# A change to a kernel

A Trainium2 kernel in raw Bass. Each change is traced through the code before it is run; then its result is given, and at the end why.

## The inputs

From the reference program:

~~~python
kernel_name = 'mk_audio_tower_d2_tok_audfeat512_r4_c8bde2'
~~~

The reference program's inputs, by name, type and shape:

~~~text
x: float32 [16, 750, 64]
L0_tok_W: float32 [128, 320]
L0_tok_b: float32 [128]
L0_tok_gamma: float32 [128]
L0_tok_beta: float32 [128]
L0_attn_Wg: float32 [384, 128]
L0_attn_bg: float32 [384]
L0_attn_Wlr: float32 [1, 128]
L0_attn_blr: float32 [1]
L0_attn_Wo: float32 [128, 128]
L0_attn_bo: float32 [128]
L0_ffn_gate_weight: float32 [128, 16]
L0_ffn_w1: float32 [16, 128, 128]
L0_ffn_b1: float32 [16, 128]
L0_ffn_w2: float32 [16, 128, 128]
L0_ffn_b2: float32 [16, 128]
L1_attn_video_embeds: float32 [64, 12, 128]
L1_attn_ln1_g: float32 [128]
L1_attn_ln1_b: float32 [128]
L1_attn_Wq: float32 [128, 128]
L1_attn_bq: float32 [128]
L1_attn_Wk: float32 [128, 128]
L1_attn_bk: float32 [128]
L1_attn_Wv: float32 [128, 128]
L1_attn_bv: float32 [128]
L1_attn_Wo: float32 [128, 128]
L1_attn_bo: float32 [128]
L1_attn_Wl: float32 [128, 128]
L1_attn_bl: float32 [128]
L1_attn_ln2_g: float32 [128]
L1_attn_ln2_b: float32 [128]
L1_attn_ln3_g: float32 [128]
L1_attn_ln3_b: float32 [128]
L1_ffn_gate_w: float32 [128, 8]
L1_ffn_gate_b: float32 [8]
L1_ffn_w1: float32 [8, 128, 256]
L1_ffn_b1: float32 [8, 256]
L1_ffn_w2: float32 [8, 256, 128]
L1_ffn_b2: float32 [8, 128]
~~~

## The kernel

This version passes the check below. Parts that the changes do not touch are left out, as marked.

~~~python
from contextlib import ExitStack
import numpy as np
import concourse.bass as bass
from concourse import mybir
ALU = mybir.AluOpType
ACT = mybir.ActivationFunctionType
F32 = mybir.dt.float32
BF16 = mybir.dt.bfloat16
AX_X = mybir.AxisListType.X
P = 128
B = 16
T_IN = 750
CTX = 5
T = T_IN - CTX + 1
C = 128
NC = 6
LAST = T - (NC - 1) * P
TP = NC * P
NCH = B * NC
PAIRS = B // 2
HALF_T = T // 2
GC = 3
GW = GC * P
# ... lines 24 to 26 left out
E0 = 16
CAP = T // E0 * 2
E1 = 8
NV = 64
FR = 12
NFREE = (384, T - 384)
EPS = 1e-5
def rows(c):
# ... lines 35 to 49 stand in the diff
        bst = sb("bst", [P, 2 * B, 6])
        bmv = sb("bmv", [P, 2])
        bsc = sb("bsc", [P, 4])
        xw = k.h[:].rearrange("p b c d -> p (b c d)")[:, 0:B * T_IN].rearrange("p (b t) -> p b t", t=T_IN)
        x_in = [sem(f"x_in{q}") for q in range(4)]
        w_in, rest_in = k.w_in, k.rest_in
        conv_ps, conv_relu, stats = sem("conv_ps"), sem("conv_relu"), sem("conv_stats")
        bn_chain, bn_sqrt = sem("bn_chain"), sem("bn_sqrt")
        yn_ready, tr_ps, h_stored, pads = sem("yn_ready"), sem("tr_ps"), sem("h_stored"), sem("pads")
        counted, zeroed = sem("c_counted"), sem("b2_zeroed")
        qb = B // 4
        with nc.Block() as block:
            @block.sync
            def _(sp):
                for ap, dram in k.first_loads:
                    sp.dma_start(ap, dram).then_inc(w_in, 16)
                for q in range(4):
                    s = slice(q * qb, (q + 1) * qb)
                    sp.dma_start(xw[0:64, s, :], k.xT[:, s, :]).then_inc(x_in[q], 16)
# ... lines 69 to 75 left out
            def _(pool):
                pool.wait_ge(w_in, 16 * len(k.first_loads))
                nc.gpsimd.tensor_copy(k.identb[:, :], k.ident[:, :])
                nc.gpsimd.memset(k.b2_0[:], 0.0).then_inc(zeroed, 1)
                nc.gpsimd.memset(k.b2_1[:], 0.0).then_inc(zeroed, 1)
# ... lines 81 to 132 left out
        with nc.Block() as block:
            @block.sync
            def _(sp):
                sp.wait_ge(rest_in, 16 * (len(k.rest_loads) + len(k.zeroed_loads)))
            @block.gpsimd
            def _(pool):
                nc.gpsimd.memset(k.h[96:128, :, NC - 1, :], 0.0).then_inc(pads, 1)
            @block.vector
            def _(dve):
                def stats(b):
                    dve.wait_ge(h_stored, b + 3)
                    for c in range(NC):
                        last = nc.vector.bn_stats(k.st[:, b * NC + c, :], k.h[:, b, c, :])
                    last.then_inc(counted, 1)
# ... lines 147 to 168 left out
            def _(act):
                act.sem_inc(h_stored, 2)
                act.wait_ge(pads, 1)
                with act.Fori(0, PAIRS) as i:
                    for par in range(2):
# ... lines 174 to 176 left out
                        nc.scalar.activation(k.h[:, b, 0:NC - 1, :],
                                             k.psf[:, o:o + 5 * P].rearrange("p (c d) -> p c d", d=P), ACT.Copy)
# ... lines 179 to 185 stand in the diff
        chain, rooted = k.norm_chain, k.norm_rooted
# ... lines 187 to 192 stand in the diff
                def link(ins):
                    n[0] += 1
                    ins.then_inc(chain, 1)
                    dve.wait_ge(chain, chain0 + n[0])
# ... lines 197 to 219 left out
            def _(act):
                act.wait_ge(chain, chain0 + 7)
                nc.scalar.activation(tmp[:, 2, :], tmp[:, 1, :], ACT.Sqrt, bias=k.eps[:, 0:1]).then_inc(rooted, 1)
                if twice:
                    act.wait_ge(chain, chain0 + 10)
                    nc.scalar.activation(tmp[:, 2, :], tmp[:, 3, :], ACT.Sqrt, bias=k.eps[:, 0:1]).then_inc(rooted, 1)
# ... lines 226 to 229 left out
class NormTranspose:
    def __init__(self, nc, k, tag, sb, sem):
        self.nc, self.k = nc, k
        self.xl = sb(tag + "xl", [P, 4, GC, P])
        self.xT = sb(tag + "xT", [P, 2, TP])
        self.normed, self.turned, self.moved = sem(tag + "normed"), sem(tag + "turned"), sem(tag + "moved")
    def norm(self, i, g, src):
        for j in range(GC):
            c = (g % 2) * GC + j
            at = i * (2 * NC) + ((g // 2) * NC + c)
            last = self.nc.vector.tensor_scalar(
                self.xl[:, g, j, :], src[:, i * 2 + g // 2, c, :], self.k.mean[:, bass.ds(at, 1)],
                self.k.rstd[:, bass.ds(at, 1)], ALU.subtract, ALU.mult)
        last.then_inc(self.normed, 1)
# ... lines 244 to 246 left out
    def next_pair(self, dve, i, src):
        for g in range(4):
            dve.wait_ge(self.turned, i * 4 + (g + 1))
            self.norm(i + 1, g, src)
    def turn(self, pe, i, g, bank):
        pe.wait_ge(self.normed, i * 4 + (g + 1))
# ... lines 253 to 255 left out
        last.then_inc(self.turned, 1)
# ... lines 257 to 259 left out
    def move(self, act, i, g, bank, scale=None, bias=None):
        act.wait_ge(self.turned, i * 4 + (g + 1))
        out = self.xT[:, g // 2, (g % 2) * GW:(g % 2 + 1) * GW]
        if scale is None:
            ins = self.nc.scalar.activation(out, self.k.ps[:, bank, 0:GW], ACT.Copy)
        else:
            ins = self.nc.scalar.activation(out, self.k.ps[:, bank, 0:GW], ACT.Identity, scale=scale, bias=bias)
        ins.then_inc(self.moved, 1)
    def scalar(self, act, i):
# ... lines 269 to 275 stand in the diff
        xT = sb("d_xT", [P, 2, 2, TP])
        kvl = sb("kvl", [P, 2, 12, 2 * C + 1])
# ... lines 278 to 293 left out
        normed, turned, moved = sem("d_normed"), sem("d_turned"), sem("d_moved")
        kv_ps, kv_ready, squared, rooted, rk_ready = (sem(x) for x in ("kv_ps", "kv_ready", "k_sq", "k_root", "rk_ready"))
        kh_ready, kT_ps, kT_ready, gram_ps, reset = (sem(x) for x in ("kh_ready", "kT_ps", "kT_ready", "gram_ps", "d_reset"))
        near, w_ps, w_ready, x_ps, d_ready, t_ps, dt_ready = (
# ... lines 298 to 300 left out
        kvs_ready, pt_ps, pt_ready, m_ps, m_ready, bb_ready, y_ps, yb_ready, h_ready, counted = (
# ... lines 302 to 328 left out
        with nc.Block() as block:
            @block.vector
            def _(dve):
                def norm(i, g):
                    for j in range(GC):
                        c = (g % 2) * GC + j
                        at = i * (2 * NC) + ((g // 2) * NC + c)
                        last = nc.vector.tensor_scalar(
                            xl[:, g, j, :], k.h[:, i * 2 + g // 2, c, :], k.mean[:, bass.ds(at, 1)],
                            k.rstd[:, bass.ds(at, 1)], ALU.subtract, ALU.mult)
                    last.then_inc(normed, 1)
# ... lines 340 to 394 left out
                def stats(i, par):
                    dve.wait_ge(h_ready, i * 4 + (2 * par + 2 + 4))
                    for c in range(NC):
                        at = i * (2 * NC) + (par * NC + c)
                        last = nc.vector.bn_stats(k.st[:, at, :], k.h[:, i * 2 + par, c, :])
                    last.then_inc(counted, 1)
# ... lines 401 to 454 left out
            def _(pool):
                pool.sem_inc(h_ready, 4)
                with pool.Fori(0, PAIRS) as i:
                    for g in range(4):
                        b, c0 = i * 2 + g // 2, (g % 2) * GC
                        pool.wait_ge(yb_ready, i * 4 + (g + 5))
                        nc.gpsimd.tensor_tensor(k.h[:, b, c0:c0 + GC, :], k.h[:, b, c0:c0 + GC, :], yb[:, g],
                                                ALU.add).then_inc(h_ready, 1)
# ... lines 463 to 530 left out
            def _(pe):
# ... lines 532 to 593 left out
                def body(i, p, before_last, last_pair):
# ... lines 595 to 632 left out
                    for g in range(4):
# ... lines 634 to 641 left out
                        last.then_inc(y_ps, 1)
# ... lines 643 to 646 left out
                        for x in PLACES[c][where]:
                            front(0, 0, c, x)
# ... lines 649 to 680 stand in the diff
                nc.vector.tensor_reduce(zs[:, 0, :], z[:], AX_X, ALU.max).then_inc(chain, 1)
                dve.wait_ge(chain, 1)
                nc.vector.tensor_tensor(z[:], z[:], zs[:, 0, :, None].to_broadcast([P, NCH, E0]),
                                        ALU.subtract).then_inc(chain, 1)
                dve.wait_ge(expd, 1)
                nc.vector.tensor_reduce(zs[:, 1, :], z[:], AX_X, ALU.add).then_inc(chain, 1)
# ... lines 687 to 720 stand in the diff
                with act.Fori(0, PAIRS) as i:
                    nt.scalar(act, i)
                    act.wait_ge(lg_ps, i + 1)
                    nc.scalar.activation(z[:, bass.ds(i * 12, 12), :],
                                         k.ps[:, 4, 0:12 * E0].rearrange("p (m e) -> p m e", e=E0),
                                         ACT.Copy).then_inc(lg_free, 1)
                act.wait_ge(chain, 2)
                nc.scalar.activation(z[:], z[:], ACT.Exp).then_inc(expd, 1)
# ... lines 729 to 742 stand in the diff
                    nt.tensor(pe, i)
                    pe.wait_ge(lg_free, i + 1)
                    for m in range(12):
                        if m % GC == 0:
                            pe.wait_ge(nt.moved, i * 4 + (m // GC + 1))
                        par, c = m // NC, m % NC
# ... lines 749 to 804 stand in the diff
def split_weights(nc, pool, w1, room):
    w1h, w1l, w_split = room
    nc.gpsimd.tensor_copy(w1h[:], w1[:]).then_inc(w_split, 1)
    pool.wait_ge(w_split, 1)
    nc.gpsimd.tensor_tensor(w1l[:], w1[:], w1h[:].bitcast(F32), ALU.subtract).then_inc(w_split, 1)
def expert_block(nc, k, tag, sb, sem, nt, gb, experts, fh, func, w1, b1, w2, gate):
# ... lines 811 to 814 left out
    normed, full, free = sem(tag + "normed"), sem(tag + "full"), sem(tag + "free")
# ... lines 816 to 833 left out
    with nc.Block() as block:
# ... lines 835 to 837 left out
            def norm(i, g):
                for j in range(GC):
                    c = (g % 2) * GC + j
                    col = i * (2 * NC) + ((g // 2) * NC + c)
                    last = nc.vector.tensor_scalar(
                        nt.xl[:, g, j, :], k.h[:, i * 2 + g // 2, c, :], k.mean[:, bass.ds(col, 1)],
                        k.rstd[:, bass.ds(col, 1)], ALU.subtract, ALU.mult)
                last.then_inc(normed, 1)
# ... lines 846 to 907 left out
        def _(pe):
# ... lines 909 to 947 left out
            turn(0, 1, 1)
# ... lines 949 to 955 stand in the diff
        r1 = sb("vr1", [P, NC])
# ... lines 957 to 960 left out
        stats, rooted, chain, normed = sem("v_stats"), sem("v_root"), sem("v_chain"), sem("v_normed")
        vt_ps, vt_ready, k_ps, v_ps, zero, laid, vd_ready = (
            sem(x) for x in ("vt_ps", "vt_ready", "vk_ps", "vv_ps", "v_zero", "v_laid", "vd_ready"))
        with nc.Block() as block:
            @block.gpsimd
            def _(pool):
                nc.gpsimd.memset(k.Kbd, 0.0).then_inc(zero, 1)
                nc.gpsimd.memset(k.Vbd, 0.0).then_inc(zero, 1)
                pool.wait_ge(vt_ready, 1)
                src = vT[:].rearrange("p (v a) -> p v a", a=NV)
                nc.gpsimd.tensor_copy(vD[:, :, 0, :], src)
                nc.gpsimd.tensor_copy(vD[:, :, 1, :], src).then_inc(vd_ready, 1)
# ... lines 973 to 1003 left out
            def _(act):
                act.wait_ge(stats, 2 * NC)
                nc.scalar.activation(r1[:, :], mv[:, :, 1], ACT.Sqrt, bias=k.eps[:, 0:1]).then_inc(rooted, 1)
                act.wait_ge(vt_ps, 1)
                nc.scalar.activation(vT[:, :], k.psf[:, 0:NC * P], ACT.Identity, scale=k.g1[:, 0:1],
                                     bias=k.b1n[:, 0:1]).then_inc(vt_ready, 1)
            @block.tensor
            def _(pe):
                for c in range(NC):
                    pe.wait_ge(normed, c + 1)
# ... lines 1014 to 1020 left out
                for v in range(FR):
                    last = nc.tensor.matmul(k.ps[:, 4 + v // 4, (v % 4) * C:(v % 4 + 1) * C],
                                            vD[:, v].rearrange("p h a -> p (h a)"), k.wv[:, :], start=True, stop=True)
# ... lines 1024 to 1030 stand in the diff
        nm = sb("nm", [P, 2, P], BF16)
        eb = sb("eb", [P, 3, FR, P])
# ... lines 1033 to 1042 left out
        counted = sem("ao_counted")
# ... lines 1044 to 1062 left out
        with nc.Block() as block:
# ... lines 1064 to 1132 left out
            def _(pe):
# ... lines 1134 to 1137 left out
                def step(i, j, past, last_pair):
# ... lines 1139 to 1167 left out
                    if past >= 3:
# ... lines 1169 to 1174 left out
                        if now:
                            pe.wait_ge(nt.moved, now[0] * 4 + (now[1] + 1))
# ... lines 1177 to 1188 left out
                for g in range(2):
                    nt.turn(pe, 0, g, 6 + g)
                for g in range(2):
# ... lines 1192 to 1198 stand in the diff
        oT = sb("oT", [P, 4, GC, P])
        bsum = sb("bsum", [P, C])
        normed, normed_v, timed, scaled, ot_ps, ot_ready, l_ps, z1, counted = (
            sem(x) for x in ("on_normed", "on_normed_v", "on_timed", "on_scaled", "ot_ps", "ot_ready", "lin_ps", "z1",
                             "z_counted"))
        def wait_normed(eng, i, g):
            eng.wait_ge(normed_v if g >= 2 else normed, i * 2 + (g % 2 + 1))
        def bc(row):
            return row[:, None, :].to_broadcast([P, GC, P])
        with nc.Block() as block:
# ... lines 1209 to 1267 left out
            def _(act):
                def norm(i, g):
                    for j in range(GC):
                        at = i * (2 * NC) + (g * GC + j)
                        last = nc.scalar.activation(
                            ol[:, g, j, :], k.big[:, i * 2 + g // 2, (g % 2) * GC + j, :], ACT.Identity,
                            scale=k.rstd[:, bass.ds(at, 1)], bias=k.mean[:, bass.ds(at, 1)])
                    last.then_inc(normed, 1)
                def body(i, last_pair):
                    for g in range(4):
                        act.wait_ge(ot_ps, i * 4 + (g + 1))
                        nc.scalar.activation(oT[:, g].rearrange("p c t -> p (c t)"), k.ps[:, g, 0:GW],
                                             ACT.Identity, scale=k.g2c[:, 0:1], bias=k.b2c[:, 0:1]).then_inc(ot_ready, 1)
                    if not last_pair:
                        for g in range(2):
                            act.wait_ge(timed, i * 4 + (g + 1))
                            norm(i + 1, g)
                for g in range(2):
# ... lines 1286 to 1292 stand in the diff
            sem(x) for x in ("an_normed", "an_timed", "an_scaled", "an_biased", "an_added", "an_counted"))
        def bc(row):
            return row[:, None, :].to_broadcast([P, GC, P])
        with nc.Block() as block:
            @block.vector
            def _(dve):
                def body(i, last_pair):
                    for g in range(4):
                        b, c0 = i * 2 + g // 2, (g % 2) * GC
                        hh = k.h[:, b, c0:c0 + GC, :]
                        dve.wait_ge(scaled, i * 4 + (g + 1))
                        if g >= 2:
                            nc.vector.tensor_tensor(ol[:, g], ol[:, g], bc(k.b3n), ALU.add).then_inc(biased, 1)
                            dve.wait_ge(biased, i * 2 + (g - 1))
                        nc.vector.tensor_tensor(hh, hh, ol[:, g], ALU.add).then_inc(added, 1)
# ... lines 1308 to 1316 left out
            def _(act):
                def norm(i, g):
                    for j in range(GC):
                        at = i * (2 * NC) + (g * GC + j)
                        last = nc.scalar.activation(
                            ol[:, g, j, :], k.big[:, i * 2 + g // 2, (g % 2) * GC + j, :], ACT.Identity,
                            scale=k.rstd[:, bass.ds(at, 1)], bias=k.mean[:, bass.ds(at, 1)])
                    last.then_inc(normed, 1)
# ... lines 1325 to 1333 left out
            def _(pool):
                with pool.Fori(0, PAIRS) as i:
                    for g in range(4):
                        pool.wait_ge(normed, i * 4 + (g + 1))
                        if g >= 2:
                            nc.gpsimd.tensor_tensor(ol[:, g], ol[:, g], bc(k.g3), ALU.mult).then_inc(scaled, 1)
                        else:
                            nc.gpsimd.tensor_tensor(ol[:, g], ol[:, g], bc(k.g3), ALU.mult).then_inc(timed, 1)
# ... lines 1342 to 1348 stand in the diff
        l2 = sb("l2", [P, NCH, E1])
        oh = sb("oh", [P, 2, NCH, E1])
# ... lines 1351 to 1356 left out
        lg_ps, biased, chain, expd, wt_ps, wt_ready = (
# ... lines 1358 to 1360 left out
        halves = split_room("e1_", sb, sem, 2 * E1)
        with nc.Block() as block:
            @block.gpsimd
            def _(pool):
                split_weights(nc, pool, k.w1_1, halves)
# ... lines 1366 to 1408 left out
            def _(act):
                with act.Fori(0, PAIRS) as i:
                    nt.scalar(act, i)
                act.wait_ge(chain, 12)
                nc.scalar.activation(mx[:, 0, :], pm[:], ACT.Exp).then_inc(expd, 1)
                act.wait_ge(wt_ps, 1)
                nc.scalar.activation(wT[:].rearrange("p c t -> p (c t)"), k.psf[:, 0:NC * P], ACT.Copy).then_inc(wt_ready, 1)
                act.wait_ge(wt_ready, 1)
# ... lines 1417 to 1435 left out
        b2_ps, b2_added, stored = sem("b2b_ps"), sem("b2b_added"), k.stored
# ... lines 1437 to 1449 left out
            def _(dve):
                for c in range(NC):
                    n = rows(c)
                    for s in range(4):
                        q = c * 4 + s
                        dve.wait_ge(b2_ps, q + 1)
                        hh = k.h[0:n, s * 4:(s + 1) * 4, c, :]
                        nc.vector.tensor_tensor(hh, hh, k.ps[0:n, q % 8, :].rearrange("p (b d) -> p b d", d=C),
                                                ALU.add).then_inc(b2_added, 1)
            @block.sync
            def _(sp):
                for c in range(NC):
                    sp.wait_ge(b2_added, 4 * (c + 1))
                    store_chunk(sp, k, c).then_inc(stored, 16)
                sp.wait_ge(stored, 16 * NC)
# ... lines 1465 to 1469 left out
def audio_tower(nc, a, out):
    k = Ctx()
    with ExitStack() as ctx:
        def sb(name, shape, dt=F32):
            return ctx.enter_context(nc.sbuf_tensor(name, shape, dt))
        k.out = out
        k.xT = a["xT"]
        k.ps = ctx.enter_context(nc.psum_tensor("banks", [P, 8, 512], F32))[:]
        k.psf = k.ps.rearrange("p b n -> p (b n)")
# ... lines 1479 to 1481 left out
        k.st = sb("st", [P, NCH, 6])
        k.eps = sb("eps", [P, 1])
        k.w_in = ctx.enter_context(nc.semaphore("w_in"))
        k.rest_in = ctx.enter_context(nc.semaphore("rest_in"))
        k.stored = ctx.enter_context(nc.semaphore("stored"))
# ... lines 1487 to 1492 stand in the diff
            group.append((t[:], dram))
            return t
        cw = a["L0_tok_WT"]
        k.wc01 = load("wc01", [P, C], cw[0:128, :], first)
        k.wc23 = load("wc23", [P, C], cw[128:256, :], first)
        k.wc4 = load("wc4", [64, C], cw[256:320, :], first)
        def col(name, src, group=rest):
            return load(name, [P, 1], a[src].rearrange("(p a) -> p a", a=1), group)
        def row(name, src, lo=0, n=C):
# ... lines 1502 to 1505 left out
        k.ident = load("ident", [P, P], a["ident"], first)
# ... lines 1507 to 1517 left out
        rest.append((k.wqb[:, C:], a["L0_attn_bg"][0:C].rearrange("(p a) -> p a", a=1)))
        k.wo0 = load("wo0", [P, C], a["L0_attn_WoT"])
        k.bo0 = row("bo0", "L0_attn_bo")
        k.gate0 = load("gate0", [P, E0], a["L0_ffn_gate_weight"])
# ... lines 1522 to 1528 stand in the diff
        k.wk = load("wk", [P, C], a["L1_attn_WkT"])
        k.wv = load("wv", [P, C], a["L1_attn_WvT"])
        k.wo1 = load("wo1", [P, C], a["L1_attn_WoT"])
        k.wl = load("wl", [P, C], a["L1_attn_WlT"])
# ... lines 1533 to 1545 left out
        k.gate1 = load("gate1", [P, E1], a["L1_ffn_gate_w"])
        k.gate_b = row("gate_b", "L1_ffn_gate_b", 0, E1)
# ... lines 1548 to 1557 stand in the diff
        norm_phase(nc, k, "n1")
        expert_choice_phase(nc, k)
# ... lines 1560 to 1571 left out
def shape_constants():
    t = np.arange(P)
    masks = []
    for s in (1,) + LEVELS:
        same = (t[:, None] // (2 * s)) == (t[None, :] // (2 * s))
        lower = same & (t[:, None] % (2 * s) >= s)
        masks.append(lower[:, t % (2 * s) < s].astype(np.float32))
    cmask = np.ascontiguousarray(np.stack(masks, axis=1))
    return {
        "ident": np.eye(P, dtype=np.float32),
# ... lines 1582 to 1587 stand in the diff
    from concourse.bass_utils import run_bass_kernel_spmd
    x = {n: np.asarray(v) for n, v in inputs.items()}
# ... lines 1590 to 1620 left out
~~~

## The check

Each version is built for the chip and then run in the instruction-level simulator with its race detector on. The run must end, and the outputs must be finite and agree with the reference within bounds. A version can fail by a data race, a semaphore race, a deadlock, NaN or inf, wrong values, a read of memory that it has not written, or a refusal by the build. The simulator fills memory that was never written with NaN and refuses most reads of bytes that still belong to an earlier tile.

## Change 1, to the kernel above

~~~diff
--- before.py
+++ after.py
@@ -35,15 +35,22 @@
     return P if c < NC - 1 else LAST
 class Ctx:
     pass
-def phase_scope(nc):
+def phase_scope(nc, k):
     stack = ExitStack()
+    taken = []
+    stack.callback(lambda: k.stale.extend(taken))
     def sb(name, shape, dt=F32):
         return stack.enter_context(nc.sbuf_tensor(name, shape, dt))
     def sem(name):
-        return stack.enter_context(nc.semaphore(name))
+        taken.append(stack.enter_context(nc.semaphore(name)))
+        return taken[-1]
     return stack, sb, sem
+def clear_stale(sp, k):
+    for s in k.stale:
+        sp.sem_clear(s)
+    k.stale.clear()
 def conv_phase(nc, k):
-    stack, sb, sem = phase_scope(nc)
+    stack, sb, sem = phase_scope(nc, k)
     with stack:
         yT = sb("yT", [P, B, T])
         yn = sb("yn", [P, 2, TP])
@@ -179,7 +186,7 @@
                         nc.scalar.activation(k.h[0:LAST, b, NC - 1, :],
                                              k.psf[0:LAST, o + 5 * P:o + 6 * P], ACT.Copy).then_inc(h_stored, 1)
 def norm_phase(nc, k, tag, twice=False, shift=False):
-    stack, sb, sem = phase_scope(nc)
+    stack, sb, sem = phase_scope(nc, k)
     with stack:
         st = k.st
         tmp = sb(tag + "tmp", [P, 4, NCH])
@@ -187,6 +194,9 @@
         chain0, rooted0 = k.norm_past
         k.norm_past = (chain0 + (12 if twice else 9 if shift else 8), rooted0 + (2 if twice else 1))
         with nc.Block() as block:
+            @block.sync
+            def _(sp):
+                clear_stale(sp, k)
             @block.vector
             def _(dve):
                 n = [0]
@@ -269,7 +279,7 @@
         for g in range(4):
             self.move(act, i, g, g)
 def delta_phase(nc, k):
-    stack, sb, sem = phase_scope(nc)
+    stack, sb, sem = phase_scope(nc, k)
     with stack:
         xl = sb("d_xl", [P, 4, GC, P])
         yb = xl
@@ -649,32 +659,107 @@
                 levels(0)
                 all_pairs(pe, body)
 def expert_choice_phase(nc, k):
-    stack, sb, sem = phase_scope(nc)
+    stack, sb, sem = phase_scope(nc, k)
     with stack:
+        HB = B // 2
+        LIST = E0 * HB * CAP
+        TILES = LIST // P
+        GROUPS = 2 * TILES // 4
+        assert LIST % (4 * P) == 0 and (HB * CAP) % 32 == 0
+        RING = 16
+        ADDS = 6
+        rounds = (CAP + 7) // 8
         nt = NormTranspose(nc, k, "r_", sb, sem)
         aff = sb("aff", [P, NC, B * E0])
         z = sb("z", [P, NCH, E0])
         zs = sb("zs", [P, 3, NCH])
         AF = sb("AF", [P, 2, T])
         work = sb("work", [P, 2, T])
-        top = sb("top", [P, 2, 8])
-        G = sb("G", [P, 2, T])
-        Gt = sb("Gt", [P, NC, B * E0])
-        gb = sb("gb", [P, 2, TP])
+        places = sb("places", [P, rounds * 8], mybir.dt.uint32)
+        pack = sb("pack", [P, 2, 2, rounds * 8])
+        listed = sb("listed", [TILES, 2, P])
+        rowf = sb("rowf", [P, TILES])
+        rowu = sb("rowu", [P, 2 * TILES], mybir.dt.uint32)
+        gates = sb("gates", [P, 2 * TILES])
+        xg = sb("xg", [P, RING, C])
+        xgT = sb("xgT", [P, 2, 4 * P])
+        hid = sb("hid", [P, 2, 4 * P])
+        ys = sb("ys", [P, RING, C])
         lg_ps, lg_free, chain, expd = (sem(x) for x in ("lg_ps", "lg_free", "sm_chain", "sm_exp"))
-        tk = [sem("topk0"), sem("topk1")]
-        af_ps, af_ready, g_ready, gt_ps, gt_ready = (
-            sem(x) for x in ("af_ps", "af_ready", "g_ready", "gt_ps", "gt_ready"))
-        halves = split_room("e0_", sb, sem, E0)
+        af_ps, af_ready, picked, packed = (sem(x) for x in ("af_ps", "af_ready", "picked", "packed"))
+        kept = [sem(f"xs_kept{g}") for g in range(4)]
+        h_kept, listed_out, listed_in = sem("h_kept"), [sem("lo0"), sem("lo1")], [sem("li0"), sem("li1")]
+        row_ps, row_moved, row_ready = sem("row_ps"), sem("row_moved"), sem("row_ready")
+        got = [sem(f"got{s}") for s in range(RING)]
+        put = [[sem(f"put{hf}_{s}") for s in range(ADDS)] for hf in range(2)]
+        t_ps, t_moved, hid_ps, hid_ready, y_ps, y_ready = (
+            sem(x) for x in ("g_t_ps", "g_t_moved", "g_hid_ps", "g_hid_ready", "g_y_ps", "g_y_ready"))
+        h_back, counted = [sem("h_back0"), sem("h_back1")], sem("g_counted")
+        xs_b = k.xs.rearrange("(b t) d -> b t d", t=T)
+        hs_b = k.hs.rearrange("(b t) d -> b t d", t=T)
+        def segments(lo, hi):
+            out = []
+            while lo < hi:
+                e = lo // (HB * CAP)
+                end = min(hi, (e + 1) * HB * CAP)
+                out.append((lo, end, e % E0))
+                lo = end
+            return out
+        def tile_parts(t):
+            out = []
+            for lo, hi, e in segments(t * P, (t + 1) * P):
+                lo, hi = lo - t * P, hi - t * P
+                if lo == 32 and hi > 64:
+                    out += [(32, 64, e), (64, hi, e)]
+                else:
+                    out.append((lo, hi, e))
+            return out
+        def put_of(t):
+            return put[t // TILES][t % TILES % ADDS]
+        def put_done(eng, t):
+            eng.wait_ge(put_of(t), 16 * (t % TILES // ADDS + 1))
         with nc.Block() as block:
-            @block.gpsimd
-            def _(pool):
-                split_weights(nc, pool, k.w1_0, halves)
+            @block.sync
+            def _(sp):
+                for c in range(NC):
+                    n = rows(c)
+                    sp.dma_start(hs_b[:, c * P:c * P + n, :].rearrange("b t d -> t b d"),
+                                 k.h[0:n, :, c, :]).then_inc(h_kept, 16)
+                for i in range(PAIRS):
+                    for g in range(4):
+                        b = i * 2 + g // 2
+                        sp.wait_ge(nt.normed, i * 4 + (g + 1))
+                        if g % 2 == 0:
+                            sp.dma_start(xs_b[b, 0:GW, :].rearrange("(j p) d -> p j d", p=P),
+                                         nt.xl[:, g]).then_inc(kept[g], 16)
+                        else:
+                            sp.dma_start(xs_b[b, GW:GW + 2 * P, :].rearrange("(j p) d -> p j d", p=P),
+                                         nt.xl[:, g, 0:2, :]).then_inc(kept[g], 16)
+                            sp.dma_start(xs_b[b, T - LAST:T, :], nt.xl[0:LAST, g, 2, :]).then_inc(kept[g], 16)
+                for hf in range(2):
+                    sp.wait_ge(packed, hf + 1)
+                    sp.dma_start(k.lists[hf].rearrange("a (p k) -> p a k", k=CAP),
+                                 pack[:, hf, :, 0:CAP]).then_inc(listed_out[hf], 16)
+                    sp.wait_ge(listed_out[hf], 16)
+                    if hf:
+                        sp.wait_ge(row_ps, hf)
+                    sp.dma_start(listed[:], k.lists[hf].rearrange("a (t s) -> t a s", s=P)).then_inc(listed_in[hf], 16)
+                for hf in range(2):
+                    for t in range((hf + 1) * TILES - ADDS, (hf + 1) * TILES):
+                        put_done(sp, t)
+                    for c in range(NC):
+                        n = rows(c)
+                        sp.dma_start(k.h[0:n, hf * HB:(hf + 1) * HB, c, :],
+                                     hs_b[hf * HB:(hf + 1) * HB, c * P:c * P + n, :].rearrange("b t d -> t b d")
+                                     ).then_inc(h_back[hf], 16)
             @block.vector
             def _(dve):
                 def body(i, last_pair):
                     if not last_pair:
-                        nt.next_pair(dve, i, k.h)
+                        for g in range(4):
+                            dve.wait_ge(nt.turned, i * 4 + (g + 1))
+                            dve.wait_ge(kept[g], i * (16 * (1 + g % 2)) + 16 * (1 + g % 2))
+                            nt.norm(i + 1, g, k.h)
                 nt.vector(dve, 0, k.h)
                 over_pairs(dve, body)
                 dve.wait_ge(lg_free, PAIRS + 1)
@@ -687,34 +772,74 @@
                 dve.wait_ge(chain, 3)
                 nc.vector.reciprocal(zs[:, 2, :], zs[:, 1, :]).then_inc(chain, 1)
                 dve.wait_ge(chain, 4)
-                by_sequence = zs[:, 2, :].rearrange("p (b c) -> p b c", c=NC)[:, :, :, None]
-                nc.vector.tensor_tensor(aff[:].rearrange("p c (b e) -> p b c e", e=E0),
-                                        z[:].rearrange("p (b c) e -> p b c e", c=NC),
-                                        by_sequence.to_broadcast([P, B, NC, E0]), ALU.mult).then_inc(chain, 1)
-                n = [0, 0]
-                def chained(hf, ins):
-                    n[hf] += 1
-                    ins.then_inc(tk[hf], 1)
-                rounds = (CAP + 7) // 8
-                for r in range(rounds):
-                    src = AF if r == 0 else work
-                    for hf in range(2):
-                        if r == 0:
-                            dve.wait_ge(af_ready, hf + 1)
-                        else:
-                            dve.wait_ge(tk[hf], n[hf])
-                        chained(hf, nc.vector.max(top[:, hf, :], src[:, hf, :]))
-                    if r == rounds - 1 and CAP % 8:
-                        for hf in range(2):
-                            dve.wait_ge(tk[hf], n[hf])
-                            chained(hf, nc.vector.memset(top[:, hf, CAP % 8:8], -1.0))
-                    for hf in range(2):
-                        dve.wait_ge(tk[hf], n[hf])
-                        chained(hf, nc.vector.match_replace(work[:, hf, :], top[:, hf, :], src[:, hf, :], -1.0))
+                inv = zs[:, 2, :].rearrange("p (b c) -> p b c", c=NC)[:, :, :, None]
+                by_expert = aff[:].rearrange("p c (h e b) -> p h b c e", h=2, b=HB)
                 for hf in range(2):
-                    dve.wait_ge(tk[hf], n[hf])
-                    nc.vector.scalar_tensor_tensor(out=G[:, hf, :], in0=work[:, hf, :], scalar=0.0,
-                                                   in1=AF[:, hf, :], op0=ALU.is_lt, op1=ALU.mult).then_inc(g_ready, 1)
+                    q = slice(hf * HB, (hf + 1) * HB)
+                    nc.vector.tensor_tensor(by_expert[:, hf], z[:].rearrange("p (b c) e -> p b c e", c=NC)[:, q],
+                                            inv[:, q].to_broadcast([P, HB, NC, E0]), ALU.mult).then_inc(chain, 1)
+                n = 0
+                for hf in range(2):
+                    dve.wait_ge(af_ready, hf + 1)
+                    for r in range(rounds):
+                        src = AF[:, hf, :] if r == 0 else work[:, r % 2, :]
+                        best = pack[:, hf, 1, r * 8:(r + 1) * 8]
+                        if r:
+                            dve.wait_ge(picked, n)
+                        nc.vector.max(best, src).then_inc(picked, 1)
+                        n += 1
+                        dve.wait_ge(picked, n)
+                        if r < rounds - 1:
+                            nc.vector.match_replace(work[:, (r + 1) % 2, :], best, src, -1.0).then_inc(picked, 1)
+                            n += 1
+                        nc.vector.max_index(places[:, r * 8:(r + 1) * 8], best, src).then_inc(picked, 1)
+                        n += 1
+                    dve.wait_ge(picked, n)
+                    nc.vector.tensor_scalar(pack[:, hf, 0, :], places[:, :], k.rowbase[:, hf:hf + 1], None,
+                                            ALU.add).then_inc(packed, 1)
+                    dve.wait_ge(packed, hf + 1)
+                for hf in range(2):
+                    dve.wait_ge(h_back[hf], 16 * NC)
+                    for b in range(hf * HB, (hf + 1) * HB):
+                        for c in range(NC):
+                            last = nc.vector.bn_stats(k.st[:, b * NC + c, :], k.h[:, b, c, :])
+                    last.then_inc(counted, 1)
+                dve.wait_ge(counted, 2)
+            @block.gpsimd
+            def _(pool):
+                def rows_of(hf):
+                    pool.wait_ge(row_moved, hf + 1)
+                    nc.gpsimd.tensor_copy(rowu[:, hf * TILES:(hf + 1) * TILES], rowf[:, :]).then_inc(row_ready, 1)
+                    pool.wait_ge(row_ready, hf + 1)
+                def gather(g):
+                    if g == GROUPS // 2:
+                        rows_of(1)
+                    if g >= RING // 4:
+                        pool.wait_ge(t_ps, g - RING // 4 + 1)
+                    for t in range(4 * g, 4 * g + 4):
+                        nc.gpsimd.indirect_dma_start(
+                            out=xg[:, t % RING, :], out_offset=None, in_=k.xs,
+                            in_offset=bass.IndirectOffsetOnAxis(ap=rowu[:, t:t + 1], axis=0),
+                        ).then_inc(got[t % RING], 16)
+                def scatter(g):
+                    pool.wait_ge(y_ready, g + 1)
+                    for t in range(4 * g, 4 * g + 4):
+                        if t % TILES >= 5:
+                            put_done(pool, t - 5)
+                        nc.gpsimd.indirect_dma_start(
+                            out=k.hs, out_offset=bass.IndirectOffsetOnAxis(ap=rowu[:, t:t + 1], axis=0),
+                            in_=ys[:, t % RING, :], in_offset=None, compute_op=ALU.add,
+                        ).then_inc(put_of(t), 16)
+                for g in range(4):
+                    pool.wait_ge(kept[g], 16 * (1 + g % 2) * PAIRS)
+                pool.wait_ge(h_kept, 16 * NC)
+                rows_of(0)
+                for g in range(3):
+                    gather(g)
+                for g in range(GROUPS):
+                    if g + 3 < GROUPS:
+                        gather(g + 3)
+                    scatter(g)
             @block.scalar
             def _(act):
                 act.sem_inc(lg_free, 1)
@@ -729,14 +854,36 @@
                 for hf in range(2):
                     act.wait_ge(af_ps, hf + 1)
                     nc.scalar.activation(AF[:, hf, :], k.psf[:, hf * 1024:hf * 1024 + T], ACT.Copy).then_inc(af_ready, 1)
-                for hf in range(2):
-                    act.wait_ge(gt_ps, hf + 1)
-                    o = 2048 + hf * 1024
-                    nc.scalar.activation(Gt[:, 0:NC - 1, hf * P:(hf + 1) * P],
-                                         k.psf[:, o:o + 5 * P].rearrange("p (c e) -> p c e", e=P), ACT.Copy)
-                    nc.scalar.activation(Gt[0:LAST, NC - 1, hf * P:(hf + 1) * P],
-                                         k.psf[0:LAST, o + 5 * P:o + 6 * P], ACT.Copy).then_inc(gt_ready, 1)
-                act.wait_ge(gt_ready, 2)
+                def move_rows(hf):
+                    act.wait_ge(row_ps, hf + 1)
+                    if hf:
+                        act.wait_ge(row_ready, hf)
+                    nc.scalar.activation(gates[:, hf * TILES:(hf + 1) * TILES], k.ps[:, 6, P:P + TILES], ACT.Copy)
+                    nc.scalar.activation(rowf[:, :], k.ps[:, 6, 0:TILES], ACT.Copy).then_inc(row_moved, 1)
+                for s in range(GROUPS + 2):
+                    if s % (GROUPS // 2) == 0 and s < GROUPS:
+                        move_rows(s // (GROUPS // 2))
+                    if s < GROUPS:
+                        act.wait_ge(t_ps, s + 1)
+                        nc.scalar.activation(xgT[:, s % 2, :], k.ps[:, s % 2, :], ACT.Copy).then_inc(t_moved, 1)
+                    if 0 <= s - 1 < GROUPS:
+                        g = s - 1
+                        act.wait_ge(hid_ps, g + 1)
+                        for lo, hi, e in segments(4 * P * g, 4 * P * (g + 1)):
+                            lo, hi = lo - 4 * P * g, hi - 4 * P * g
+                            last = nc.scalar.activation(hid[:, g % 2, lo:hi], k.ps[:, 2 + g % 2, lo:hi],
+                                                        ACT.Gelu_apprx_tanh, bias=k.b1_0[:, e:e + 1])
+                        last.then_inc(hid_ready, 1)
+                    if s >= 2:
+                        g = s - 2
+                        act.wait_ge(y_ps, g + 1)
+                        for j in range(4):
+                            t = 4 * g + j
+                            if t >= RING:
+                                put_done(act, t - RING)
+                            last = nc.scalar.activation(ys[:, t % RING, :], k.ps[:, 4 + g % 2, j * P:(j + 1) * P],
+                                                        ACT.Copy, scale=gates[:, t:t + 1])
+                        last.then_inc(y_ready, 1)
             @block.tensor
             def _(pe):
                 with pe.Fori(0, PAIRS) as i:
@@ -749,56 +896,58 @@
                         last = nc.tensor.matmul(k.ps[:, 4, m * E0:(m + 1) * E0], nt.xT[:, par, c * P:(c + 1) * P],
                                                 k.gate0[:, :], start=True, stop=True)
                     last.then_inc(lg_ps, 1)
-                pe.wait_ge(chain, 5)
+                pe.wait_ge(chain, 6)
                 for hf in range(2):
                     for c in range(NC):
                         n = rows(c)
                         last = nc.tensor.transpose(k.psf[:, hf * 1024 + c * P:hf * 1024 + c * P + n],
                                                    aff[0:n, c, hf * P:(hf + 1) * P], k.ident[0:n, 0:n])
                     last.then_inc(af_ps, 1)
-                for hf in range(2):
-                    pe.wait_ge(g_ready, hf + 1)
-                    for c in range(NC):
-                        n = rows(c)
-                        last = nc.tensor.transpose(k.psf[0:n, 2048 + hf * 1024 + c * P:2048 + hf * 1024 + (c + 1) * P],
-                                                   G[:, hf, c * P:c * P + n], k.ident[:, :])
-                    last.then_inc(gt_ps, 1)
-        expert_block(nc, k, "e0_", sb, sem, nt, gb, E0, 1, ACT.Gelu_apprx_tanh, halves, k.b1_0, k.w2_0,
-                     lambda i, c, par, e, n: Gt[0:n, c, bass.ds(i * (2 * E0) + par * E0 + e, 1)])
-        b2_ps, b2_added, b2_counted = sem("b2_ps"), sem("b2_added"), sem("b2_counted")
-        with nc.Block() as block:
-            @block.tensor
-            def _(pe):
-                for q in range(2 * NC):
-                    hf, c = q // NC, q % NC
-                    n = rows(c)
-                    if q >= 4:
-                        pe.wait_ge(b2_added, q - 3)
-                    for s in range(2):
-                        last = nc.tensor.matmul(k.ps[0:n, (q % 4) * 2 + s, :], G[:, hf, c * P:c * P + n],
-                                                k.b2_0[:, s * 4:(s + 1) * 4, :].rearrange("p b d -> p (b d)"),
-                                                start=True, stop=True)
-                    last.then_inc(b2_ps, 1)
-            @block.vector
-            def _(dve):
-                def stats(q):
-                    hf, c = q // NC, q % NC
-                    dve.wait_ge(b2_added, q + 1)
-                    for b in range(hf * 8, hf * 8 + 8):
-                        last = nc.vector.bn_stats(k.st[:, b * NC + c, :], k.h[:, b, c, :])
-                    last.then_inc(b2_counted, 1)
-                for q in range(2 * NC):
-                    hf, c = q // NC, q % NC
-                    n = rows(c)
-                    dve.wait_ge(b2_ps, q + 1)
-                    o = (q % 4) * 1024
-                    hh = k.h[0:n, hf * 8:(hf + 1) * 8, c, :]
-                    nc.vector.tensor_tensor(hh, hh, k.psf[0:n, o:o + 1024].rearrange("p (b d) -> p b d", d=C),
-                                            ALU.add).then_inc(b2_added, 1)
-                    if q:
-                        stats(q - 1)
-                stats(2 * NC - 1)
-                dve.wait_ge(b2_counted, 2 * NC)
+                def turn_rows(hf):
+                    pe.wait_ge(listed_in[hf], 16)
+                    if hf:
+                        pe.wait_ge(row_moved, hf)
+                    for a in range(2):
+                        last = nc.tensor.transpose(k.ps[:, 6, a * P:a * P + TILES], listed[:, a, :],
+                                                   k.ident[0:TILES, 0:TILES])
+                    last.then_inc(row_ps, 1)
+                for s in range(GROUPS + 2):
+                    if s % (GROUPS // 2) == 0 and s < GROUPS:
+                        turn_rows(s // (GROUPS // 2))
+                    if s < GROUPS:
+                        if s >= 2:
+                            pe.wait_ge(t_moved, s - 1)
+                        else:
+                            pe.wait_ge(af_ready, 2)
+                        for j in range(4):
+                            t = 4 * s + j
+                            pe.wait_ge(got[t % RING], 16 * (t // RING + 1))
+                            last = nc.tensor.transpose(k.ps[:, s % 2, j * P:(j + 1) * P], xg[:, t % RING, :],
+                                                       k.ident[:, :])
+                        last.then_inc(t_ps, 1)
+                    if 0 <= s - 1 < GROUPS:
+                        g = s - 1
+                        pe.wait_ge(t_moved, g + 1)
+                        if g >= 2:
+                            pe.wait_ge(hid_ready, g - 1)
+                        for lo, hi, e in segments(4 * P * g, 4 * P * (g + 1)):
+                            lo, hi = lo - 4 * P * g, hi - 4 * P * g
+                            last = nc.tensor.matmul(k.ps[:, 2 + g % 2, lo:hi], k.w1_0[:, e, :], xgT[:, g % 2, lo:hi],
+                                                    start=True, stop=True)
+                        last.then_inc(hid_ps, 1)
+                    if s >= 2:
+                        g = s - 2
+                        pe.wait_ge(hid_ready, g + 1)
+                        if g >= 2:
+                            pe.wait_ge(y_ready, g - 1)
+                        for j in range(4):
+                            for lo, hi, e in tile_parts(4 * g + j):
+                                out = k.ps[lo:hi, 4 + g % 2, j * P:(j + 1) * P]
+                                nc.tensor.matmul(out, hid[:, g % 2, j * P + lo:j * P + hi], k.w2_0[:, e, :],
+                                                 start=True, stop=False)
+                                last = nc.tensor.matmul(out, k.ident[:, e:e + 1].to_broadcast([P, hi - lo]), k.b2_0[:, :],
+                                                        start=False, stop=True)
+                        last.then_inc(y_ps, 1)
 def split_room(tag, sb, sem, n):
     return (sb(tag + "w1h", [P, n, P], mybir.dt.float32r), sb(tag + "w1l", [P, n, P], mybir.dt.float32r),
             sem(tag + "w_split"))
@@ -949,7 +1098,7 @@
             pe.wait_ge(w_split, 2)
             over_pairs(pe, body)
 def video_phase(nc, k):
-    stack, sb, sem = phase_scope(nc)
+    stack, sb, sem = phase_scope(nc, k)
     with stack:
         st = sb("vst", [P, NC, 6])
         mv = sb("vmv", [P, NC, 2])
@@ -1024,7 +1173,7 @@
                     if v % 4 == 3:
                         last.then_inc(v_ps, 1)
 def attention_phase(nc, k):
-    stack, sb, sem = phase_scope(nc)
+    stack, sb, sem = phase_scope(nc, k)
     with stack:
         nt = NormTranspose(nc, k, "a_", sb, sem)
         qT = sb("qT", [P, 2, TP])
@@ -1192,7 +1341,7 @@
                     query(0, g, 4 + g)
                 over_steps(pe, step)
 def attention_out_phase(nc, k):
-    stack, sb, sem = phase_scope(nc)
+    stack, sb, sem = phase_scope(nc, k)
     with stack:
         ol = sb("ol", [P, 4, GC, P])
         og = sb("og", [P, 4, GC, P])
@@ -1286,7 +1435,7 @@
                     norm(0, g)
                 over_pairs(act, body)
 def attention_add_phase(nc, k):
-    stack, sb, sem = phase_scope(nc)
+    stack, sb, sem = phase_scope(nc, k)
     with stack:
         ol = sb("ol3", [P, 4, GC, P])
         normed, timed, scaled, biased, added, counted = (
@@ -1342,7 +1491,7 @@
                             pool.wait_ge(timed, i * 2 + (g + 1))
                             nc.gpsimd.tensor_tensor(ol[:, g], ol[:, g], bc(k.b3n), ALU.add).then_inc(scaled, 1)
 def token_choice_phase(nc, k):
-    stack, sb, sem = phase_scope(nc)
+    stack, sb, sem = phase_scope(nc, k)
     with stack:
         nt = NormTranspose(nc, k, "t_", sb, sem)
         lg = sb("lg", [P, NCH, E1])
@@ -1487,6 +1636,7 @@
         k.norm_chain, k.norm_rooted = (
             ctx.enter_context(nc.semaphore(x)) for x in ("norm_chain", "norm_rooted"))
         k.norm_past = (0, 0)
+        k.stale = []
         first, rest = [], []
         def load(name, shape, dram, group=rest, dt=F32):
             t = sb(name, shape, dt)
@@ -1522,7 +1672,8 @@
         k.w1_0 = load("w1_0", [P, E0, P], a["L0_ffn_w1"].rearrange("e d f -> d e f"))
         k.w2_0 = load("w2_0", [P, E0, C], a["L0_ffn_w2"].rearrange("e f d -> f e d"))
         k.b1_0 = load("b1_0", [P, E0], a["L0_ffn_b1T"])
-        k.b2_0 = sb("b2_0", [P, 8, C])
+        k.b2_0 = sb("b2_0", [P, C])
+        k.rowbase = load("rowbase", [P, 2], a["rowbase"])
         k.b2_1 = sb("b2_1", [P, B, C])
         k.video = load("video", [P, NC, C], a["video"].rearrange("(c p) d -> p c d", p=P))
         k.wq = load("wq", [P, C], a["L1_attn_WqT"])
@@ -1548,10 +1699,13 @@
         k.w1_1 = load("w1_1", [P, 2 * E1, P], a["L1_ffn_w1T"])
         k.w2_1 = load("w2_1", [P, 2 * E1, C], a["L1_ffn_w2"].rearrange("e (f p) d -> p (e f) d", p=P))
         k.b1_1 = load("b1_1", [P, 2 * E1], a["L1_ffn_b1T"])
-        block_diagonal = [(k.b2_0[b * E0:(b + 1) * E0, b, :], a["L0_ffn_b2"]) for b in range(8)]
+        block_diagonal = [(k.b2_0[0:E0, :], a["L0_ffn_b2"])]
         block_diagonal += [(k.b2_1[b * E1:(b + 1) * E1, b, :], a["L1_ffn_b2"]) for b in range(B)]
         k.first_loads, k.rest_loads, k.zeroed_loads = first, rest, block_diagonal
         k.identb = sb("identb", [P, P], BF16)
+        k.xs = nc.dram_tensor("xs", (B * T, C), F32, kind="Internal").ap()
+        k.hs = nc.dram_tensor("hs", (B * T, C), F32, kind="Internal").ap()
+        k.lists = nc.dram_tensor("lists", (2, 2, E0 * (B // 2) * CAP), F32, kind="Internal").ap()
         conv_phase(nc, k)
         norm_phase(nc, k, "n0")
         delta_phase(nc, k)
@@ -1582,6 +1736,7 @@
         "cmask": cmask,
         "upper": np.triu(np.ones((P, P), np.float32), 1),
         "prio": np.arange(E1, 0, -1).astype(np.float32),
+        "rowbase": ((np.arange(P)[:, None] % (B // 2) + np.arange(2) * (B // 2)) * T).astype(np.float32),
     }
 def kernel(**inputs):
     import concourse.bacc as bacc
~~~

### Trace

**Step 1. The diff by hunk.**
- `phase_scope(nc, k)` records each phase's semaphores and adds them to `k.stale` when the scope closes.
- `norm_phase` gains an SP body that clears `k.stale`.
- `expert_choice_phase` is rewritten. Buffers: `places`, `pack`, `listed`, `rowf`, `rowu`, `gates`, rings `xg`/`ys`, `xgT`, `hid`. DRAM: `xs`, `hs`, `lists`. Removed: `G`, `Gt`, `gb`, `top`, `halves`, the `expert_block` call and the b2 block.
- SP, DVE, Pool, ACT and PE get new bodies using banks 0 to 6.
- `b2_0` becomes [P, C]; `rowbase` is loaded; one b2 load replaces eight.

**Step 2. Constants.** CAP = 46·2 = 92, HB·CAP = 736, LIST = 11776, TILES = 92, GROUPS = 46, rounds = 12. 11776/512 = 23 and 736/32 = 23, so both asserts hold. `listed` has 92 partitions. Space: added about 29.4 KB per partition; removed G 5968, Gt 6144, gb 6144, halves 16384 and 3584 of `b2_0`. It shrinks.

**Step 3. Staging normalised rows.** Does DVE overwrite `xl[:, g]` under a store? DVE waits `kept[g]` for 16(i+1) (g even) or 32(i+1) (g odd), matching one or two DMAs per trip. At i=0, g=1 it waits 32, both stores. Trip i+1's stores need the next `normed`, so no later increment can fill an earlier count. Rows 0–383, 384–639 and 640–745 (T−LAST = 640) cover all of `xs`. `turned` still covers PE's read. The last trip is covered by Pool's `kept[g]` waits for 128 or 256.

**Step 4. Residual copy.** Six DMAs fill all `hs` rows, 640 + 106 = 746. Pool waits `h_kept` 96, their full sum, before the first scatter. No unwritten DRAM row is read.

**Step 5. Affinities.** `by_expert` makes column h·128 + e·8 + b. The two multiplies raise `chain` to 5 and 6; PE waits 6. AF partition e·8+b matches `rowbase`, (p%8 + 8·hf)·746.

**Step 6. Selection.** r=0 reads AF and writes work[1]; r=1 reads work[1] and writes work[0]; r=2 writes work[1]. Could that write land under round 1's `max_index`, which reads work[1]? `dve.wait_ge(picked, n)` at the start of r=2 includes it. `best` is waited before use. At r=11 no replace is issued. 96 values are written, 92 stored. On half 1, `places` is overwritten after `packed` 1, and work[1] after the final `picked` wait. Row numbers reach at most 11935, exact in fp32. Replaced entries are −1 while softmax values are positive, so no entry is picked twice.

**Step 7. Lists.** SP waits `packed`, writes `lists[hf]`, waits `listed_out[hf]` 16, then loads `listed`. For half 1, `row_ps` 1 guards overwriting `listed`. Slot order is e·736 + b·92 + k, which `segments` uses with e%16. Bank 6 receives columns 0–91 and 128–219; PE's second turn waits `row_moved` 1, after both ACT reads. ACT's `rowf` rewrite waits `row_ready` 1.

**Step 8. `gates` on ACT.** ACT writes it and later uses it as a scale. Is that same-engine read ordered? The later copy to `rowf` increments `row_moved`, and ACT is strict FIFO by the Trainium skill's queue notes. Pool waits that, gathers, PE waits `got`, and ACT waits `t_ps` before scaling. For half 1, group 23's gathers follow `rows_of(1)`, so the same chain holds.

**Step 9. Rings.** Gather group 4 waits `t_ps` 1, which frees slots 0–3; `got[0]` next targets 32. ACT at t=16 waits for scatter 0 before rewriting ys[0]. Scatter 6 reuses put[0][0]; scatter 5 waited for tile 0 earlier, so only one increment stream per semaphore is in flight. SP's last waits: tile 86 is 15·16 on index 2, tile 90 is 16·16 on index 0.

**Step 10. Pipeline and banks.** Banks 0/1 wait `t_moved` s−1, or `af_ready` 2 for s<2; that also frees 2/3. Bank 4's logits were read before `chain`. Hidden banks wait `hid_ready` g−1; output banks wait `y_ready` g−1. xgT[s%2]: ACT at step s waits `t_ps` s+1, issued after the matmuls of group s−2; the Trainium skill says matmuls complete in program order. hid: `hid_ps` g+1 follows the y matmuls of g−2 likewise.

**Step 11. Deadlock at the half boundary.** Pool at g=20 enters gather(23) and waits `row_moved` 2. ACT reaches that at s=23, needing `row_ps` 2. PE at s=23 needs `listed_in[1]` and `row_moved` 1. To finish s=22, ACT needs y of group 20 and scatters 64–67; Pool issued those at g=16. PE at s=22 needs gather(22), issued at g=19. No cycle. At s=46 and 47 only the tails run.

**Step 12. PE operands.** Expert boundaries fall at partitions 96, 64, 32 or 0. A run from 32 to 128 is cut at 64, leaving starts 0, 32, 64, 96 with no crossing run from 32. Each start/accumulate pair finishes before another start in its bank. The bias matmul's stationary operand has step 0, which selects row e of b2; rows 16–127 are zeroed in the conv phase.

**Step 13. Accumulating scatters.** The skill warns that an accumulate beside another access of the same bytes can lose it, and that indices in one DMA must be unique. Tiles t−4 to t−1 may be in flight with t. A sequence recurs one expert later; the least slot distance is 736−91 = 645. Tiles four apart are at most 639 slots apart, so they share no row; within a half, tile t−5 is waited for and older ones transitively. A tile of 128 slots has each sequence once, so no repeat. Halves hold different sequences, so `h_back[0]` reads rows half 1 never touches. A detector charging the whole of `hs` to each indirect DMA could still object; that is not visible here.

**Step 14. Return and statistics.** SP waits all last puts, writes k.h; earlier DVE reads precede via `normed`, and the copy reads via Pool's `h_kept`. DVE waits 96 per half, then `counted` 2. Pad rows keep their values.

**Step 15. Clearing.** `norm_chain` and `norm_rooted` are not in `taken`, so no live count is wiped. This phase's DMA semaphores are all waited to full before its block ends. Other phases' endings are partly left out, so the order of their last increments cannot be checked.

**Step 16. Weighing.** No printed line yields a fault. The riskiest access is the overlapping accumulate into `hs`, closed by `put_done(pool, t - 5)` and distance 645. The remaining doubts are the detector's view of indirect rows and the clears. The forecast is a pass.

Verdict before the run: it passes the check (chance of passing: 71 in 100).

### Result

The version passed the check. It also gave the right result on a Trainium2 chip.

## Why change 1 passed

A near version failed with a semaphore race:

~~~text
SemaphoreRace: Pool (I-6839) increments semaphore 199:put4 from 240 to 256 and is not ordered after SP (I-5597)'s wait for it >= 240, which can be met by Pool (I-6804) (incremented it to 240) and also by this update: on hardware the wait may pass after either.
~~~

From that version to this one (the hunks that bear on the fault; 11 others are left out):

~~~diff
--- before.py
+++ after.py
@@ -682,5 +692,5 @@
         row_ps, row_moved, row_ready = sem("row_ps"), sem("row_moved"), sem("row_ready")
         got = [sem(f"got{s}") for s in range(RING)]
-        put = [sem(f"put{s}") for s in range(ADDS)]
+        put = [[sem(f"put{hf}_{s}") for s in range(ADDS)] for hf in range(2)]
         t_ps, t_moved, hid_ps, hid_ready, y_ps, y_ready = (
             sem(x) for x in ("g_t_ps", "g_t_moved", "g_hid_ps", "g_hid_ready", "g_y_ps", "g_y_ready"))
@@ -705,6 +715,8 @@
                     out.append((lo, hi, e))
             return out
+        def put_of(t):
+            return put[t // TILES][t % TILES % ADDS]
         def put_done(eng, t):
-            eng.wait_ge(put[t % ADDS], 16 * (t // ADDS + 1))
+            eng.wait_ge(put_of(t), 16 * (t % TILES // ADDS + 1))
         with nc.Block() as block:
             @block.sync
@@ -818,5 +830,5 @@
                             out=k.hs, out_offset=bass.IndirectOffsetOnAxis(ap=rowu[:, t:t + 1], axis=0),
                             in_=ys[:, t % RING, :], in_offset=None, compute_op=ALU.add,
-                        ).then_inc(put[t % ADDS], 16)
+                        ).then_inc(put_of(t), 16)
                 for g in range(4):
                     pool.wait_ge(kept[g], 16 * (1 + g % 2) * PAIRS)
~~~

The easiest place to break was the half boundary of the accumulate scatters into `hs`. After half 0, SP waits for tiles 86 to 91 with `put_done(sp, t)`, then copies those rows back to `k.h`, while Pool goes straight on with half 1 and waits for none of these SP steps.

In the near version both halves shared `put[t % ADDS]`. SP's wait for 240 on `put4` is tile 88's: 88 % 6 = 4, 16·(14 + 1) = 240. The increment from 240 to 256 fits tile 94. Tile 94 has `t % TILES` = 2, so `if t % TILES >= 5` gives it no wait, and nothing orders it after SP's wait or after tile 88's increment. The message says the wait can be met by either update. That rule comes from the message; the DMA skill page adds that two DMAs in flight on one semaphore can mix partial counts, so SP's wait on `put4` could pass before tile 88 landed (not run on a chip).

`put = [[sem(f"put{hf}_{s}") ...` with `put_of(t)` ends the sharing. `put[0][4]` stops at 240 and tile 94 increments `put[1][2]`, which SP's half 0 waits never name. ACT's waits on tile t−16 are safe because, except for tiles 87 to 91, Pool waits for that tile before it issues the next one on the same semaphore: tile 6 goes out only after tile 5's wait for tile 0. For tiles 87 to 91, which Pool never waits for, the split again serves, since no later tile increments their semaphores.

The trace in hindsight. The forecast was right. Step 9 comes nearest to the deciding place: its counts hold (tile 86 is 240 on index 2, tile 90 is 256 on index 0), but it asks only whether two increments are in flight together. It never asks whether half 1's increments can overtake SP's half 0 waits, nor says that separate `put` rows prevent it; step 13's distances and disjoint sequences guard the data, not the count. The result settles step 13's doubt about the detector and indirect rows. Step 15 rested partly on left-out endings of other phases; the checker raised nothing there.

To carry over. When one engine waits late on a DMA semaphore that another engine keeps incrementing in a later half, check that the later increments are ordered after that wait or after the increments it counts, or go to a separate semaphore.
